# A change to a kernel

A Trainium2 kernel in raw Bass. Each change is traced through the code before it is run; then its result is given, and at the end why.

## The inputs

From the reference program:

~~~python
kernel_name = 'mk_conv_attn_hybrid_d2_conv_nhwc512_r4_e9dcb6'
~~~

The reference program's inputs, by name, type and shape:

~~~text
x: float32 [8, 48, 48, 128]
L0_conv_W_in: float32 [128, 512]
L0_conv_conv_k: float32 [3, 3, 1, 256]
L0_conv_W_xproj: float32 [256, 40]
L0_conv_W_dt: float32 [8, 256]
L0_conv_b_dt: float32 [256]
L0_conv_A_log: float32 [16]
L0_conv_Dskip: float32 [256]
L0_conv_W_dtN: float32 [256, 16]
L0_conv_b_dtN: float32 [16]
L0_conv_ln_g: float32 [256]
L0_conv_ln_b: float32 [256]
L0_conv_W_out: float32 [256, 128]
L0_conv_b_out: float32 [128]
L1_attn_norm_gamma: float32 [128]
L1_attn_w_qkv: float32 [384, 128]
L1_attn_w_out: float32 [128, 128]
L1_attn_out_gamma: float32 [128]
L1_ffn_Wg: float32 [128, 8]
L1_ffn_W1: float32 [8, 128, 384]
L1_ffn_W2: float32 [8, 384, 128]
L1_ffn_W3: float32 [8, 128, 384]
L1_ffn_b3: float32 [8, 384]
~~~

## The kernel

This version passes the check below. Parts that the changes do not touch are left out, as marked.

~~~python
from contextlib import ExitStack
import numpy as np
import concourse.bass as bass
from concourse import mybir
ALU = mybir.AluOpType
ACT = mybir.ActivationFunctionType
AX = mybir.AxisListType
# ... lines 8 to 13 stand in the diff
DI, NS, RK = 256, 16, 8
HV = DI // P
T = 384
ROWS = T // W
NC = L // T
TT = T // P
NT = L // P
JB = P // NS
NB = DI // JB
QD = 4
NH, DH = 8, 16
# ... lines 25 to 37 stand in the diff
    idx = np.arange(P)
    group = (idx[:, None] // 4 == idx[None, :] // 4).astype(np.float32) / 4
    heads = (idx[:, None] // DH == idx[None, :] // DH).astype(np.float32)
    mean = np.full((P, P), 1.0 / DI, np.float32)
# ... lines 42 to 50 stand in the diff
    with ExitStack() as ctx:
        def sb(name, shape, dt=F32):
            return ctx.enter_context(nc.sbuf_tensor(name, shape, dt))
# ... lines 54 to 60 stand in the diff
        w_z = sb("w_z", [P, DI])
        w_xp = sb("w_xp", [P, HV, RK + 2 * NS])
# ... lines 63 to 65 left out
        w_out = sb("w_out", [P, HV, D])
        b_out, ones = sb("b_out", [1, D]), sb("ones", [1, P])
        vecs = sb("vecs", [P, 16])
        w_qkv = sb("w_qkv", [P, 3 * D])
# ... lines 70 to 77 stand in the diff
        gx = sb("gx", [P, H + 2, W + 2])
        t1 = sb("t1", [P, NT, D])
        big_t = sb("big_t", [P, L])
        big_k = sb("big_k", [P, L])
        big_u = sb("big_u", [P, NT, D])
        qv = sb("qv", [P, 2, NT, D])
# ... lines 84 to 107 left out
        st = sb("st", [P, NT, 6])
        mv = sb("mv", [P, NT, 2])
        r1, r2, nb = (sb(n, [P, NT]) for n in ("r1", "r2", "nb"))
# ... lines 111 to 117 stand in the diff
        ps_dt, ps_x, ps_y, ps_conv = (psum(n) for n in ("ps_dt", "ps_x", "ps_y", "ps_conv"))
        ps_main, ps_h, ps_g, ps_sum = (psum(n) for n in ("ps_main", "ps_h", "ps_g", "ps_sum"))
        class Next:
            def __init__(self, j):
                self.j = j
        class Sem:
            def __init__(self, name, per, unit=1, first=0):
                self.sem = ctx.enter_context(nc.semaphore(name))
                self.per, self.unit, self.first = per, unit, first
            def at(self, i, k):
                if isinstance(i, Next):
                    return i.j * (self.per * self.unit) + (self.first + (self.per + k) * self.unit)
                return i * (self.per * self.unit) + (self.first + k * self.unit)
        banks = [ps_main, ps_h, ps_g, ps_sum]
        MAIN, HB, GB, SB = range(4)
# ... lines 133 to 135 left out
            scan_uses += [f"{name}{c + dc}" for name, n, dc in BESIDE if 0 <= c + dc < NC]
# ... lines 137 to 149 stand in the diff
            aux_of[name] = (b, aux_per[b])
            aux_per[b] += 1
        bank_names = ("main", "h", "g", "sum")
        aux_full = [Sem(f"{bank_names[b]}_full", aux_per[b]) for b in range(4)]
        aux_free = [Sem(f"{bank_names[b]}_free", aux_per[b], first=1) for b in range(4)]
        def aux(name):
            return banks[aux_of[name][0]]
        def free(i, name):
            b, k = aux_of[name]
            return aux_free[b].sem, aux_free[b].at(i, k)
        def full(i, name):
            b, k = aux_of[name]
            return aux_full[b].sem, aux_full[b].at(i, k + 1)
        def read(i, name):
            b, k = aux_of[name]
            return aux_free[b].sem, aux_free[b].at(i, k + 1)
        def fills(name):
            return aux_full[aux_of[name][0]].sem
        def frees(name):
            return aux_free[aux_of[name][0]].sem
# ... lines 170 to 176 left out
        SC = NB * NC
        s_const = Sem("s_const", 0)
        s_half = Sem("s_half", 0)
        s_clear, s_setup, s_rate = Sem("s_clear", 0), Sem("s_setup", 0), Sem("s_rate", 0)
# ... lines 181 to 189 left out
        s_dtread = Sem("s_dtread", SC, first=1)
        s_xrep = Sem("s_xrep", SC)
        s_xread = Sem("s_xread", SC, first=1)
# ... lines 193 to 202 left out
        s_xc = Sem("s_xc", 2 * NC, first=1)
        s_gn = Sem("s_gn", 2)
# ... lines 205 to 212 stand in the diff
        s_qexp = Sem("s_qexp", 1)
        s_q = Sem("s_q", 1)
        s_top, s_topexp = Sem("s_top", 1), Sem("s_topexp", 1)
        act_step, act_post = Sem("act_step", ACT_STEPS[0]), Sem("act_post", ACT_STEPS[1])
# ... lines 217 to 244 stand in the diff
                (state[:, 0:6, :].rearrange("p s t -> p (s t)"), a["conv_k"].broadcast_to([P, 9 * DI])),
                (w_xp[:, :, :], a["w_xp"].rearrange("(h p) n -> p h n", p=P)),
                (w_dtn[:, :, :], a["w_dtn"].rearrange("(h p) n -> p h n", p=P)),
                (w_dt[:, :], a["w_dt"]),
# ... lines 249 to 255 stand in the diff
            n_const = 16 * len(loads)
            def stack(i, c, k):
                s_full, dst_of = ((s_xstack, x_stack), (s_dtstack, dt_stack))[k]
                sp.wait_ge(s_lo.sem, s_lo.at(i, 2 * c + k + 1))
                for part in range(PARTS):
# ... lines 261 to 285 stand in the diff
            image(None, B - 1)
        @block.gpsimd
        def _(pool):
# ... lines 289 to 296 stand in the diff
                        k = NB * c + n
                        pool.wait_ge(s_state.sem, s_state.at(i, k + 1))
# ... lines 299 to 307 stand in the diff
            pe.wait_ge(s_clear.sem, N_CLEAR)
            pe.wait_ge(s_setup.sem, N_SETUP)
            def transposes(i, names, src):
                for g, name in enumerate(names):
                    pe.wait_ge(*free(i, name))
                    for k in range(TT):
                        ins = pe.transpose(aux(name)[:, P * k:P * k + P], src(TT * g + k), eye[:, :])
                    ins.then_inc(fills(name), 1)
# ... lines 316 to 318 left out
            def group_norm(i):
                for k, name in enumerate(("gm", "gv")):
                    pe.wait_ge(*free(i, name))
                    pe.wait_ge(s_gn.sem, s_gn.at(i, k + 1))
                    pe.matmul(aux(name)[:, 0:1], group[:, :], gmv[:, 2 * k:2 * k + 1], start=True, stop=True).then_inc(fills(name), 1)
            def halves(i, name, lhs, rhs, rows=P, inputs=()):
                pe.wait_ge(*free(i, name))
                for x in other_bank(name, *inputs):
                    pe.wait_ge(*read(i, x))
                for hf in range(HV):
                    ins = pe.matmul(aux(name)[0:rows, 0:T], lhs[:, hf, :], rhs[:, hf, :], start=hf == 0, stop=hf == HV - 1)
                ins.then_inc(fills(name), 1)
            def conv(i, c, hf, tap):
                if tap == 0:
                    pe.wait_ge(s_xc.sem, s_xc.at(i, 2 * c + hf))
# ... lines 334 to 398 left out
            def finish(i, c, name):
# ... lines 400 to 407 left out
                if name != "out":
                    src = y if name == "mean" else y_sq
# ... lines 410 to 443 left out
            def attend_context(i):
# ... lines 445 to 451 left out
                ins.then_inc(fills("ctx"), 1)
                pe.wait_ge(*free(i, "ctx2"))
                for x in other_bank("ctx2", "ctx"):
                    pe.wait_ge(*read(i, x))
                pe.matmul(aux("ctx2")[:, 0:D], ctx_t[:, :], w_proj[:, :], start=True, stop=True).then_inc(fills("ctx2"), 1)
            def attend_out(i):
                pe.wait_ge(s_q.sem, s_q.at(i, 1))
                transposes(i, [f"qT{g}" for g in range(NC)], lambda k: qv[:, 0, k, :])
                for g in range(NC):
                    name = f"ao{g}"
                    pe.wait_ge(*free(i, name))
                    for x in other_bank(name, "ctx2", f"qT{g}"):
                        pe.wait_ge(*read(i, x))
# ... lines 465 to 467 left out
                    ins.then_inc(fills(name), 1)
            def route(i):
                for g in range(NC):
                    name = f"uT{g}"
                    pe.wait_ge(s_xn.sem, s_xn.at(i, 2 * NC + g + 1))
                    pe.wait_ge(*free(i, name))
                    for k in range(TT):
                        ins = pe.transpose(aux(name)[:, P * k:P * k + P], big_u[:, TT * g + k, :], eye[:, :])
                    ins.then_inc(fills(name), 1)
                pe.wait_ge(*free(i, "logit"))
                for x in other_bank("logit", *(f"uT{g}" for g in range(NC))):
                    pe.wait_ge(*read(i, x))
# ... lines 480 to 503 stand in the diff
                    for tap in range(9):
                        conv(i, c, hf, tap)
            def first(i, lo, hi):
# ... lines 507 to 526 left out
            with pe.Fori(0, B - 1) as j:
# ... lines 528 to 533 left out
                first(i, 0, 6)
                attend_out(j)
                convs(i, 1)
# ... lines 537 to 560 stand in the diff
            act.wait_ge(s_rate.sem, 2)
# ... lines 562 to 566 left out
            def tie(j, ins):
                count[1] += 1
                ins.then_inc(act_post.sem, 1)
                act.wait_ge(act_post.sem, act_post.at(j, count[1]))
# ... lines 571 to 574 left out
            def evacuate(i, name, dst, src, func=ACT.Copy, **kw):
                act.wait_ge(*full(i, name))
                act.activation(dst, src, func, **kw).then_inc(frees(name), 1)
            roots = [0]
            def root(j, buf):
# ... lines 580 to 582 left out
                act.activation(buf, buf, ACT.Exp, scale=-0.5).then_inc(s_root.sem, 1)
            def load(i):
                logs()
                act.wait_ge(aux_free[MAIN].sem, aux_free[MAIN].at(i, 0))
                image = i.j + 1 if isinstance(i, Next) else i
                rows = a["x"][bass.ds(image, 1)].rearrange("o (k p) d -> p (o k) d", p=P)
# ... lines 589 to 595 stand in the diff
                    evacuate(i, f"xT{g}", gx[:, 1 + ROWS * g:1 + ROWS * g + ROWS, 1:1 + W],
                             aux(f"xT{g}")[:, 0:T].rearrange("p (r w) -> p r w", w=W))
            def group_norm(i):
                group_var = gmv[:, 5:6]
                act.wait_ge(*read(i, "gv"))
                link(i, act.activation(group_var, group_var, ACT.Ln))
                act.activation(group_var, group_var, ACT.Exp, scale=-0.5).then_inc(s_groot.sem, 1)
            def copy_conv(i, c, hf):
# ... lines 604 to 606 left out
                act.activation(xc[:, c % 3, hf, :], ps_conv[:, 0:T], ACT.Copy).then_inc(s_xc.sem, 1)
            def copy_C(i, c):
                if c >= 2:
                    act.wait_ge(s_prod.sem, s_prod.at(i, NB * (c - 1)))
                evacuate(i, f"C{c}", c_rep[:, c % 2, :], aux(f"C{c}")[:, 0:T])
            def copy_B(i, c):
                if c >= 1:
                    act.wait_ge(*read(i, f"dtN{c - 1}"))
# ... lines 615 to 621 left out
            def softplus(i, c, k):
                if k == 0:
                    act.wait_ge(*read(i, f"dt1{c}"))
# ... lines 625 to 634 left out
            def first_part(i, c, k):
# ... lines 636 to 642 left out
                src = dt if k else xc[:, c % 3]
# ... lines 644 to 684 left out
            def finish(i, c, n):
# ... lines 686 to 688 left out
                    inverse_root(i, c, n - 11)
# ... lines 690 to 701 stand in the diff
                    act.wait_ge(s_dtrep.sem, s_dtrep.at(i, k + 1))
                    if k >= 2:
                        act.wait_ge(s_state.sem, s_state.at(i, k - 1))
                    act.activation(decay[:, n % 2, :], ps_dt[:, 0:T], ACT.Exp, scale=decay_rate).then_inc(s_dtread.sem, 1)
# ... lines 706 to 719 left out
            def normalise(i, k, src, dst):
                act.wait_ge(s_coef.sem, s_coef.at(i, k + 1))
                for g in range(NC):
                    for t in range(TT * g, TT * g + TT):
                        ins = act.activation(dst[:, t, :], src[:, t, :], ACT.Identity, bias=nb[:, t:t + 1], scale=r1[:, t:t + 1])
                    ins.then_inc(s_xn.sem, 1)
# ... lines 726 to 729 left out
            def attend_project(i):
# ... lines 731 to 734 left out
                act.wait_ge(s_out.sem, s_out.at(i, 0))
# ... lines 736 to 738 left out
            def attend_context(i):
                for g in (NC - 3, NC - 2, NC - 1):
                    act.wait_ge(*read(i, f"kT{g}"))
                act.wait_ge(s_kmax.sem, s_kmax.at(i, 1))
                act.activation(big_k[:, :], big_k[:, :], ACT.Exp, bias=k_col[:, 0:1], accum_out=k_col[:, 1:2]).then_inc(s_kexp.sem, 1)
                act.wait_ge(s_qsub.sem, s_qsub.at(i, 1))
                act.activation(qv[:, 0], qv[:, 0], ACT.Exp).then_inc(s_qexp.sem, 1)
# ... lines 746 to 752 left out
            def attend_norm(i):
                root(i, r1[:, :])
                ao = big_k[:, :].rearrange("p (k d) -> p k d", d=D)
                normalise(i, 1, ao, ao)
            def route(i):
                root(i, r1[:, :])
                normalise(i, 2, acc, big_u)
                for g in range(NC):
# ... lines 761 to 766 stand in the diff
            def first(i, lo, hi):
# ... lines 768 to 786 left out
            with act.Fori(0, B - 1) as j:
# ... lines 788 to 796 left out
                first(i, 0, 6)
# ... lines 798 to 800 left out
                first(i, 6, 13)
# ... lines 802 to 810 stand in the diff
            count[:], roots[0] = (0, 0), 0
# ... lines 812 to 814 left out
            attend_context(j)
# ... lines 816 to 823 stand in the diff
        @block.vector
        def _(dve):
            dve.wait_ge(s_const.sem, n_const)
            for k, (dst, src) in enumerate(((w_b, w_xp[:, :, RK:RK + NS]), (w_c, w_xp[:, :, RK + NS:RK + 2 * NS]), (w_n, w_dtn[:, :, :]))):
                for hf in range(HV):
                    dve.tensor_copy(dst[:, hf, :].rearrange("p (n j) -> p n j", j=JB),
                                    src[:, hf, :].unsqueeze(2).broadcast_to([P, NS, JB])).then_inc(s_setup.sem, 1)
            taps = state[:, 0:6, :].rearrange("p s t -> p (s t)").rearrange("p (k d) -> p k d", d=DI)
            for tap in range(9):
                dve.tensor_tensor(w_conv[:, tap, :], y[:, 0, 0:DI], taps[:, tap, :], ALU.mult).then_inc(s_setup.sem, 1)
            dve.tensor_scalar(w_qkv[:, :], w_qkv[:, :], norm_gamma, None, ALU.mult).then_inc(s_setup.sem, 1)
            dve.tensor_copy(copy[:, :, :].rearrange("p (s b) m -> p s (b m)", s=2), prod[0:32 * PARTS, 0:2, 0:256]).then_inc(s_setup.sem, 1)
            dve.wait_ge(s_clear.sem, N_CLEAR)
            dve.wait_ge(s_setup.sem, N_SETUP)
            dve.tensor_scalar(vecs[:, 4:8], vecs[:, 4:8], 0.5, None, ALU.mult).then_inc(s_half.sem, 1)
# ... lines 839 to 843 left out
            def tie(j, ins):
                count[1] += 1
                ins.then_inc(dve_post.sem, 1)
                dve.wait_ge(dve_post.sem, dve_post.at(j, count[1]))
            def turn(i):
                for g in range(NC):
                    dve.wait_ge(*read(i, f"xT{g}"))
# ... lines 851 to 876 left out
            def project(i, c, n):
                if n in (2, 14):
                    k = 0 if n == 2 else 1
                    src = dt if k else xc[:, c % 3]
# ... lines 881 to 990 left out
            def attend_context(i):
# ... lines 992 to 1005 left out
                dve.tensor_tensor(q, q, q_max[:, :].unsqueeze(2).broadcast_to([P, NT * NH, DH]), ALU.mult).then_inc(s_q.sem, 1)
                dve.wait_ge(*full(i, "ctx"))
                dve.tensor_tensor(ctx_t[:, :], aux("ctx")[:, 0:D], heads[:, :], ALU.mult).then_inc(frees("ctx"), 1)
                dve.wait_ge(*full(i, "ctx2"))
                dve.tensor_scalar(ctx_o[:, :], aux("ctx2")[:, 0:D], k_col[:, 3:4], DH ** -0.5, ALU.mult, ALU.mult).then_inc(frees("ctx2"), 1)
            def attend_norm(i):
                for g in (NC - 3, NC - 2, NC - 1):
                    dve.wait_ge(*read(i, f"ao{g}"))
                ao = big_k[:, :].rearrange("p (k d) -> p k d", d=D)
                stats(i, 1, ao)
                dve.wait_ge(s_xn.sem, s_xn.at(i, 2 * NC))
                tie(i, dve.tensor_tensor(ao, ao, out_gamma[:, :].unsqueeze(1).broadcast_to([P, NT, D]), ALU.mult))
                tie(i, dve.tensor_tensor(acc, t1[:, :, :], ao, ALU.add))
            def route(i):
                stats(i, 2, acc)
                dve.wait_ge(*full(i, "logit"))
                dve.tensor_copy(logit[:, :, :].rearrange("p k e -> p (k e)"), aux("logit")[:, 0:NT * NE])
                for t in range(NT):
                    ins = dve.max(top[:, t, :], aux("logit")[:, NE * t:NE * t + NE])
                ins.then_inc(frees("logit"), 1)
                dve.wait_ge(*read(i, "logit"))
                dve.tensor_tensor(gw[:, 0, :], top[:, :, 1], top[:, :, 0], ALU.subtract).then_inc(s_top.sem, 1)
                for t in range(NT):
                    ins = dve.max_index(where[:, t, :], top[:, t, :], logit[:, t, :])
                tie(i, ins)
                tie(i, dve.tensor_copy(place[:, :, :], where[:, :, :]))
                dve.wait_ge(s_topexp.sem, s_topexp.at(i, 1))
                tie(i, dve.tensor_scalar(gw[:, 1, :], gw[:, 0, :], 1.0, None, ALU.add))
# ... lines 1034 to 1065 stand in the diff
            def scans(i, j):
                for c in range(NC):
                    scan(i, c, j)
                for n in range(NB):
# ... lines 1070 to 1075 left out
            with dve.Fori(0, B - 1) as j:
# ... lines 1077 to 1082 left out
                first(i, 0, 6)
                attend_norm(j)
# ... lines 1085 to 1092 stand in the diff
            count[:], roots[0] = (0, 0), 0
            attend_start(j)
# ... lines 1095 to 1104 stand in the diff
    from concourse import mybir as _mybir
    from concourse.bass_utils import run_bass_kernel_spmd as _run
    v = {k: _np.asarray(x) for k, x in v.items()}
    s, t, f = "L0_conv_", "L1_attn_", "L1_ffn_"
    halves = lambda x: x.reshape(HV, P).T
    states = lambda x: _np.repeat(x, JB).reshape(P, 1)
    arrays = {
        "x": v["x"].reshape(B, L, D), "w_in": v[s + "W_in"], "conv_k": v[s + "conv_k"].reshape(1, 9 * DI),
        "w_xp": v[s + "W_xproj"], "w_dt": v[s + "W_dt"], "w_dtn": v[s + "W_dtN"], "w_out": v[s + "W_out"],
        "b_out": v[s + "b_out"].reshape(1, D),
        "vecs": _np.concatenate([halves(v[s + "b_dt"]), halves(v[s + "Dskip"]), halves(v[s + "ln_g"]), halves(v[s + "ln_b"]),
# ... lines 1116 to 1123 stand in the diff
    given, aps = {}, {}
    for name in _ORDER:
        x = _np.ascontiguousarray(arrays[name])
# ... lines 1127 to 1132 left out
~~~

## The check

Each version is built for the chip and then run in the instruction-level simulator with its race detector on. The run must end, and the outputs must be finite and agree with the reference within bounds. A version can fail by a data race, a semaphore race, a deadlock, NaN or inf, wrong values, a read of memory that it has not written, or a refusal by the build. The simulator fills memory that was never written with NaN and refuses most reads of bytes that still belong to an earlier tile.

## Change 1, to the kernel above

~~~diff
--- before.py
+++ after.py
@@ -8,6 +8,7 @@
 F32 = mybir.dt.float32
 BF16 = mybir.dt.bfloat16
 U32 = mybir.dt.uint32
+I32 = mybir.dt.int32
 P = 128
 B, H, W, D = 8, 48, 48, 128
 L = H * W
@@ -25,13 +26,17 @@
 NE, F = 8, 384
 MF = F // P
 PARTS = 3
-N_CLEAR, N_SETUP = 3, 17
-ACT_STEPS, DVE_STEPS = (13,4), (63,45)
+N_CLEAR, N_SETUP = 4, 17
+ACT_STEPS, DVE_STEPS = (13,4), (63,58)
 BESIDE = (("dtr", 0, 1), ("dt0", 2, 1), ("dt1", 4, 1), ("mean", 7, -1), ("var", 10, -1), ("B", 12, 1), ("dtN", 14, 1),
           ("C", 16, 1), ("out", 18, -1), ("z0", 20, 1), ("z1", 24, 1))
 CONV_AT = (1, 12)
 FOLD_LAG = 3
-GROUP = 4
+TOP = 2
+NU = (TOP * L + NE * (P - 1)) // P
+NSC = TOP * NT
+TILE0, TILE_STEP, GATHER0 = NSC + 4, 3, 174
+WS = 3
 HS = 8
 def constants():
     eye = np.eye(P, dtype=np.float32)
@@ -42,9 +47,12 @@
     r = np.arange(32 * PARTS) % 32
     copy = np.stack([(r[:, None] == JB * b + idx[None, :] % JB) for b in range(4)], 1)
     fold = np.stack([(JB * b + idx[:, None] % JB == np.arange(32)[None, :]) for b in range(4)], 1)
-    iota = np.broadcast_to(np.arange(NE, dtype=np.float32), (P, NE))
+    iota = np.broadcast_to(np.arange(NU, dtype=np.float32), (P, NU))
+    before = (idx[:, None] < idx[None, :]).astype(np.float32)
+    running = np.broadcast_to(np.tile((np.arange(NT) > 0).astype(np.float32), NE), (P, NE * NT))
     return {
-        "eye": eye, "group": group, "heads": heads, "mean": mean, "iota": np.ascontiguousarray(iota),
+        "eye": eye, "group": group, "heads": heads, "mean": mean, "iota": np.ascontiguousarray(iota), "before": before,
+        "full": np.ones((P, P), np.float32), "running": np.ascontiguousarray(running),
         "copy": np.ascontiguousarray(copy.astype(np.float32)), "fold": np.ascontiguousarray(fold.astype(np.float32)),
     }
 def build(nc, a):
@@ -54,7 +62,8 @@
         def psum(name):
             return ctx.enter_context(nc.psum_tensor(name, [P, 512], F32))
         eye, group, heads, mean = (sb(n, [P, P]) for n in ("eye", "group", "heads", "mean"))
-        iota = sb("iota", [P, NE])
+        before, full_ones = sb("before", [P, P]), sb("full_ones", [P, P])
+        iota, running = sb("iota", [P, NU]), sb("running", [P, NE, NT])
         fold = sb("fold", [P, 4, 32])
         copy = sb("copy", [32 * PARTS, 4, P], BF16)
         w_conv = sb("w_conv", [P, 9, DI])
@@ -70,8 +79,7 @@
         w_proj = sb("w_proj", [P, D])
         out_gamma = sb("out_gamma", [P, D])
         w_gate = sb("w_gate", [P, NE])
-        b3 = sb("b3", [P, NE, MF])
-        w1, w3, w2 = (sb(n, [P, 2, F]) for n in ("w1", "w3", "w2"))
+        w_exp = sb("w_exp", [P, WS, 3 * F + MF])
         b_dt, d_skip, ln_g, ln_b = (vecs[:, 2 * k:2 * k + 2] for k in range(4))
         b_dtn, decay_rate, eps_ln, norm_gamma = (vecs[:, k:k + 1] for k in (8, 9, 10, 11))
         x_tok = sb("x_tok", [P, NT, D])
@@ -111,7 +119,13 @@
         q_max, q_sum = sb("q_max", [P, NT * NH]), sb("q_sum", [P, NT * NH])
         k_col = sb("k_col", [P, 4])
         ctx_t, ctx_o = sb("ctx_t", [P, D]), sb("ctx_o", [P, D])
-        logit, top, gate, pick = (sb(n, [P, NT, NE]) for n in ("logit", "top", "gate", "pick"))
+        logit, top = (sb(n, [P, NT, NE]) for n in ("logit", "top"))
+        each = [big_k[:, NE * NT * k:NE * NT * (k + 1)].rearrange("p (e t) -> p e t", e=NE) for k in range(7)]
+        chosen, (both_of, upto, earlier, rank, picked) = each[0:TOP], each[TOP:]
+        tally = sb("tally", [P, 4, NE])
+        owner = big_k[:, NE * NT * 7:NE * NT * 7 + NU * NE].rearrange("p (u e) -> p u e", e=NE)
+        tile_expert, expert_of = sb("tile_expert", [P, NU]), sb("expert_of", [P, NU], I32)
+        pos, row_of = sb("pos", [P, TOP, NT]), sb("row_of", [P, NSC], I32)
         where = sb("where", [P, NT, NE], U32)
         place = sb("place", [P, NT, NE])
         gw = sb("gw", [P, 4, NT])
@@ -137,13 +151,12 @@
         scan_uses += [f"{name}{NC - 1}" for name, n, dc in BESIDE if dc == -1]
         attn_uses = [f"xnT{g}" for g in range(NC)] + [f"kT{g}" for g in range(NC)] + [f"qv{g}" for g in range(NT // 2)]
         attn_uses += [f"ek{g}" for g in range(NC)] + ["ctx", "ctx2"] + [f"qT{g}" for g in range(NC)]
-        attn_uses += [f"ao{g}" for g in range(NC)] + [f"uT{g}" for g in range(NC)] + ["logit"]
-        MO = NE * NC * MF
+        attn_uses += [f"ao{g}" for g in range(NC)] + [f"uT{g}" for g in range(NC)] + ["logit", "rank"]
         placed = [(name, MAIN) for name in scan_uses]
         placed += [(name, (HB, GB, SB)[n % 3]) for n, name in enumerate(attn_uses)]
-        for u in range(MO):
-            placed += [(f"h{u}", HB), (f"g{u}", GB)]
-        placed += [(f"moe{g}", SB) for g in range(NE * NC)]
+        placed += [("T0", HB)]
+        for u in range(NU):
+            placed += [(f"h{u}", HB), (f"g{u}", GB), (f"moe{u}", SB)] + [(f"T{u + 1}", HB)] * (u + 1 < NU)
         aux_of = {}
         aux_per = [0] * 4
         for name, b in placed:
@@ -205,8 +218,14 @@
         s_var = Sem("s_var", 4)
         s_root = Sem("s_root", 4)
         s_groot = Sem("s_groot", 1)
-        s_htanh = Sem("s_htanh", MO)
-        s_gated = Sem("s_gated", MO)
+        s_htanh = Sem("s_htanh", NU)
+        s_sorted = Sem("s_sorted", 2)
+        s_init = Sem("s_init", 0)
+        s_scatter = Sem("s_scatter", NSC, 16)
+        s_uload = Sem("s_uload", NU, 16, first=16)
+        s_ostore = Sem("s_ostore", NU, 16)
+        s_gather = Sem("s_gather", NSC, 16)
+        s_added = Sem("s_added", 1, first=1)
         s_coef = Sem("s_coef", 3)
         s_xn = Sem("s_xn", 3 * NC)
         s_qsub = Sem("s_qsub", 1)
@@ -217,28 +236,32 @@
         dve_step, dve_post = Sem("dve_step", DVE_STEPS[0]), Sem("dve_post", DVE_STEPS[1])
         s_kmax = Sem("s_kmax", 1)
         s_kexp = Sem("s_kexp", 1)
-        s_w = [Sem(f"s_w{b}", NE // 2, 48) for b in range(2)]
+        s_w = [Sem(f"s_w{b}", (NU + WS - 1 - b) // WS, 16) for b in range(WS)]
         s_out = Sem("s_out", 1, 16, first=16)
         acc = qv[:, 0]
-        hidden = qv[:, 1].rearrange("p k d -> p (k d)").rearrange("p (s t) -> p s t", t=T)
-        silu = big_k[:, :].rearrange("p (s t) -> p s t", t=T)
-        HID = L // T
-        SLOTS = SC + GROUP + 1
-        assert GROUP * NE * NC == SC
-        def unit_at(k):
-            return MF * (k // GROUP) + k % GROUP if k < SC and k % GROUP < MF else None
-        def sums_at(k):
-            return k // GROUP - 1 if k % GROUP == GROUP - 1 and k >= GROUP else None
-        def add_at(k):
-            return k // GROUP - 2 if k % GROUP == 0 and k >= 2 * GROUP else None
+        qv_rest = qv[:, 1].rearrange("p k d -> p (k d)").rearrange("p (s t) -> p s t", t=F)
+        HID = 4
+        hidden, silu = qv_rest[:, 0:HID], qv_rest[:, HID:HID + 2]
+        tiles = big_t[:, :].rearrange("p (s d) -> p s d", d=D)
+        UIN = 4
+        u_in, u_t, u_out = tiles[:, 0:UIN], tiles[:, UIN:UIN + 3], tiles[:, UIN + 3:2 * UIN + 3]
+        gathered = (big_u[:, :, :], big_k[:, :].rearrange("p (k d) -> p k d", d=D))
+        rows_in = nc.dram_tensor("rows_in", [NU * P, D], F32, kind="Internal").ap()
+        rows_out = nc.dram_tensor("rows_out", [NU * P, D], F32, kind="Internal").ap()
+        def tile_at(k, shift):
+            u, r = divmod(k - TILE0 - shift, TILE_STEP)
+            return u if r == 0 and 0 <= u < NU else None
+        assert TILE0 + TILE_STEP * NU + 4 <= GATHER0 <= SC
         block = ctx.enter_context(nc.Block())
         n_const = 0
+        N_INIT = 16 * -(-NU // NT)
         @block.sync
         def _(sp):
             nonlocal n_const
             loads = [
                 (eye[:, :], a["eye"]), (group[:, :], a["group"]), (heads[:, :], a["heads"]), (mean[:, :], a["mean"]),
-                (iota[:, :], a["iota"]), (fold[:, :, :], a["fold"]),
+                (iota[:, :], a["iota"]), (before[:, :], a["before"]), (full_ones[:, :], a["full"]),
+                (running[:, :, :], a["running"].rearrange("p (e t) -> p e t", e=NE)), (fold[:, :, :], a["fold"]),
                 (prod[0:32 * PARTS, 0:2, 0:256].rearrange("p s t -> p s t"),
                  a["copy"].rearrange("p (s b) m -> p s (b m)", s=2)),
                 (y[:, 0, 0:DI], a["w_in"][:, 0:DI]), (w_z[:, :], a["w_in"][:, DI:2 * DI]),
@@ -249,7 +272,7 @@
                 (w_out[:, :, :], a["w_out"].rearrange("(h p) n -> p h n", p=P)),
                 (b_out[:, :], a["b_out"]), (vecs[:, 0:10], a["vecs"]), (vecs[:, 11:12], a["norm_gamma"]),
                 (w_qkv[:, :], a["w_qkv"]), (w_proj[:, :], a["w_proj"]), (out_gamma[:, :], a["out_gamma"].broadcast_to([P, D])),
-                (w_gate[:, :], a["w_gate"]), (b3[:, :, :], a["b3"]),
+                (w_gate[:, :], a["w_gate"]),
             ]
             for dst, src in loads:
                 sp.dma_start(dst, src).then_inc(s_const.sem, 16)
@@ -261,25 +284,33 @@
                     for q in range(QD):
                         dst = dst_of[32 * part:32 * part + 32, c % 2].rearrange("p (h q) t -> p h q t", q=QD)[:, :, q, :]
                         sp.dma_start(dst, parts[32 * q:32 * q + 32, part]).then_inc(s_full.sem, 16)
-            def weights(j, e):
-                if e < 2:
-                    sp.wait_ge(aux_free[SB].sem, aux_free[SB].at(j, 0))
-                else:
-                    sp.wait_ge(*read(j, f"moe{NC * (e - 1) - 1}"))
-                for dst, src in ((w1, a["w1"]), (w3, a["w3"])):
-                    sp.dma_start(dst[:, e % 2, :], src[e]).then_inc(s_w[e % 2].sem, 16)
-                sp.dma_start(w2[:, e % 2, :].rearrange("p (m d) -> p m d", m=MF),
-                             a["w2"][e].rearrange("(m p) d -> p m d", p=P)).then_inc(s_w[e % 2].sem, 16)
+            def load_tile(j, u):
+                if u == 0:
+                    sp.wait_ge(s_scatter.sem, s_scatter.at(j, NSC))
+                if u >= UIN:
+                    sp.wait_ge(*full(j, f"T{u - UIN}"))
+                sp.dma_start(u_in[:, u % UIN, :], rows_in[P * u:P * u + P, :]).then_inc(s_uload.sem, 16)
+            def store_tile(j, u):
+                if u == 0:
+                    sp.wait_ge(s_added.sem, s_added.at(j, 0))
+                sp.wait_ge(*read(j, f"moe{u}"))
+                sp.dma_start(rows_out[P * u:P * u + P, :], u_out[:, u % UIN, :]).then_inc(s_ostore.sem, 16)
             def image(i, j):
                 for k in range(-NB, SC):
                     c, n = k // NB + 1, k % NB
-                    if j is not None and k == -NB:
-                        weights(j, 0)
-                        weights(j, 1)
                     if i is not None and c < NC and n in (6, 17):
                         stack(i, c, 0 if n == 6 else 1)
-                    if j is not None and k >= SC // NE and k % (SC // NE) == 6 and k // (SC // NE) + 1 < NE:
-                        weights(j, k // (SC // NE) + 1)
+                    if j is not None:
+                        if tile_at(k, -4) is not None:
+                            load_tile(j, tile_at(k, -4))
+                        if tile_at(k, 4) is not None:
+                            store_tile(j, tile_at(k, 4))
+            sp.wait_ge(s_clear.sem, N_CLEAR)
+            zeros = rows_in.rearrange("(k p) d -> p k d", p=P)
+            for k in range(0, NU, NT):
+                n = min(NT, NU - k)
+                sp.dma_start(zeros[:, k:k + n, :], big_u[:, 0:n, :]).then_inc(s_init.sem, 16)
+            sp.wait_ge(s_init.sem, N_INIT)
             image(0, None)
             with sp.Fori(0, B - 1) as j:
                 image(Next(j), j)
@@ -289,8 +320,27 @@
             pool.memset(gx[:, :, :], 0.0).then_inc(s_clear.sem, 1)
             pool.memset(ones[:, :], 1.0).then_inc(s_clear.sem, 1)
             pool.memset(eps_ln, 1e-5).then_inc(s_clear.sem, 1)
+            pool.memset(big_u[:, :, :], 0.0).then_inc(s_clear.sem, 1)
             pool.wait_ge(s_clear.sem, N_CLEAR)
-            def products(i):
+            pool.wait_ge(s_init.sem, N_INIT)
+            def scatter(j, g):
+                if g == 0:
+                    pool.wait_ge(s_xn.sem, s_xn.at(j, 3 * NC))
+                    pool.wait_ge(s_sorted.sem, s_sorted.at(j, 2))
+                    pool.wait_ge(s_uload.sem, s_uload.at(j, 0))
+                pool.indirect_dma_start(rows_in, bass.IndirectOffsetOnAxis(ap=row_of[:, g:g + 1], axis=0),
+                                        big_u[:, g % NT, :], None).then_inc(s_scatter.sem, 16)
+            def gather(j, g):
+                if g == 0:
+                    pool.wait_ge(s_ostore.sem, s_ostore.at(j, NU))
+                pool.indirect_dma_start(gathered[g // NT][:, g % NT, :], None, rows_out,
+                                        bass.IndirectOffsetOnAxis(ap=row_of[:, g:g + 1], axis=0)).then_inc(s_gather.sem, 16)
+            def experts(j, k):
+                if k < NSC:
+                    scatter(j, k)
+                if 0 <= k - GATHER0 < NSC:
+                    gather(j, k - GATHER0)
+            def products(i, j):
                 for c in range(NC):
                     pool.wait_ge(*read(i, f"C{c}"))
                     for n in range(NB):
@@ -299,9 +349,15 @@
                         if k >= HS:
                             pool.wait_ge(s_fold.sem, s_fold.at(i, (k - HS) // QD + 1))
                         pool.tensor_tensor(prod[:, n % HS, :], state[:, n % HS, :], c_rep[:, c % 2, :], ALU.mult).then_inc(s_prod.sem, 1)
-            products(0)
+                        if j is not None:
+                            experts(j, k)
+            products(0, None)
             with pool.Fori(0, B - 1) as j:
-                products(Next(j))
+                products(Next(j), j)
+                for k in range(SC, GATHER0 + NSC):
+                    experts(j, k)
+            for k in range(GATHER0 + NSC):
+                experts(B - 1, k)
         @block.tensor
         def _(pe):
             pe.wait_ge(s_const.sem, n_const)
@@ -480,24 +536,38 @@
                 for k in range(NT):
                     ins = pe.matmul(aux("logit")[:, NE * k:NE * k + NE], big_t[:, P * k:P * k + P], w_gate[:, :], start=True, stop=True)
                 ins.then_inc(fills("logit"), 1)
+            def sort(i):
+                pe.wait_ge(s_sorted.sem, s_sorted.at(i, 1))
+                pe.wait_ge(*free(i, "rank"))
+                o = aux("rank")[:, 0:NE * NT]
+                pe.matmul(o, before[:, :], both_of[:, :, :], start=True, stop=False)
+                pe.matmul(o, full_ones[:, :], earlier[:, :, :], start=False, stop=True)
+                pe.matmul(aux("rank")[:, NE * NT:NE * NT + NE], full_ones[:, :], upto[:, :, NT - 1],
+                          start=True, stop=True).then_inc(fills("rank"), 1)
             def experts(j, k):
-                u, s = unit_at(k), sums_at(k)
+                u = tile_at(k, 0)
                 if u is not None:
-                    e, g, m = u // (NC * MF), u // MF % NC, u % MF
-                    if u % (NC * MF) == 0:
-                        pe.wait_ge(s_w[e % 2].sem, s_w[e % 2].at(j, e // 2 + 1))
-                    for name, w in ((f"h{u}", w1), (f"g{u}", w3)):
+                    pe.wait_ge(*read(j, f"T{u}"))
+                    pe.wait_ge(s_w[u % WS].sem, s_w[u % WS].at(j, u // WS + 1))
+                    for name, o in ((f"h{u}", 0), (f"g{u}", F)):
                         pe.wait_ge(*free(j, name))
-                        pe.matmul(aux(name)[:, 0:T], w[:, e % 2, P * m:P * m + P], big_t[:, T * g:T * g + T],
-                                  start=True, stop=True).then_inc(fills(name), 1)
-                if s is not None:
-                    e, name = s // NC, f"moe{s}"
+                        for m in range(MF):
+                            ins = pe.matmul(aux(name)[:, P * m:P * m + P], w_exp[:, u % WS, o + P * m:o + P * m + P],
+                                            u_t[:, u % 3, :], start=True, stop=True)
+                        ins.then_inc(fills(name), 1)
+                u = tile_at(k, -2)
+                if u is not None:
+                    pe.wait_ge(s_uload.sem, s_uload.at(j, u + 1))
+                    pe.wait_ge(*free(j, f"T{u}"))
+                    pe.transpose(aux(f"T{u}")[:, 0:P], u_in[:, u % UIN, :], eye[:, :]).then_inc(fills(f"T{u}"), 1)
+                u = tile_at(k, 2)
+                if u is not None:
+                    name = f"moe{u}"
                     pe.wait_ge(*free(j, name))
-                    pe.wait_ge(*read(j, f"g{MF * s + MF - 1}"))
-                    for t in range(TT):
-                        for m in range(MF):
-                            ins = pe.matmul(aux(name)[:, P * t:P * t + P], hidden[:, (MF * s + m) % HID, P * t:P * t + P],
-                                            w2[:, e % 2, P * m:P * m + P], start=m == 0, stop=m == MF - 1)
+                    pe.wait_ge(*read(j, f"g{u}"))
+                    for m in range(MF):
+                        ins = pe.matmul(aux(name)[:, 0:P], hidden[:, u % HID, P * m:P * m + P],
+                                        w_exp[:, u % WS, 2 * F + P * m:2 * F + P * m + P], start=m == 0, stop=m == MF - 1)
                     ins.then_inc(fills(name), 1)
             def convs(i, c):
                 for hf in range(HV):
@@ -537,24 +607,25 @@
                 first(i, 6, 13)
                 route(j)
                 first(i, 13, NB)
+                sort(j)
                 scans(i, j)
-                for k in range(SC, SLOTS):
-                    experts(j, k)
             j = B - 1
             attend_project(j)
             attend_context(j)
             attend_out(j)
             route(j)
-            for k in range(SLOTS):
+            sort(j)
+            for k in range(SC):
                 experts(j, k)
         @block.scalar
         def _(act):
-            for s in (*aux_free, s_dtread, s_xread, s_xc, s_out):
+            for s in (s_uload, s_added, *aux_free, s_dtread, s_xread, s_xc, s_out):
                 act.sem_inc(s.sem, s.first)
             act.wait_ge(s_const.sem, n_const)
             act.wait_ge(s_clear.sem, N_CLEAR)
             act.wait_ge(s_setup.sem, N_SETUP)
             act.wait_ge(s_half.sem, 1)
+            act.wait_ge(s_init.sem, N_INIT)
             act.activation(y_rs[:, 0:1], decay_rate, ACT.Exp).then_inc(s_rate.sem, 1)
             act.wait_ge(s_rate.sem, 1)
             act.activation(decay_rate, y_rs[:, 0:1], ACT.Copy, scale=-1.0).then_inc(s_rate.sem, 1)
@@ -589,7 +660,7 @@
                 for c in range(NC):
                     act.dma_start(x_tok[:, TT * c:TT * c + TT, :], rows[:, TT * c:TT * c + TT, :]).then_inc(s_x.sem, 16)
             def store(j):
-                act.wait_ge(aux_free[SB].sem, aux_free[SB].at(j, aux_per[SB]))
+                act.wait_ge(s_added.sem, s_added.at(j, 1))
                 act.dma_start(a["out"][bass.ds(j, 1)].rearrange("o (k p) d -> p (o k) d", p=P), acc).then_inc(s_out.sem, 16)
             def turn(i):
                 for g in range(NC):
@@ -690,12 +761,28 @@
                 if n == 14:
                     affine(i, c)
             def experts(j, k):
-                u = unit_at(k)
+                u = tile_at(k, -5)
                 if u is not None:
+                    e = act.value_load(expert_of[0:1, u:u + 1], min_val=0, max_val=NE - 1)
+                    if u < WS:
+                        act.wait_ge(aux_free[SB].sem, aux_free[SB].at(j, 0))
+                    else:
+                        act.wait_ge(*full(j, f"moe{u - WS}"))
+                    act.dma_start(w_exp[:, u % WS, :], a["w_exp"][bass.ds(e, 1)].rearrange("o p f -> p (o f)")).then_inc(s_w[u % WS].sem, 16)
+                u = tile_at(k, 0)
+                if u is not None:
+                    act.wait_ge(*full(j, f"h{u}"))
                     if u >= 2:
                         act.wait_ge(*read(j, f"g{u - 2}"))
-                    act.wait_ge(*full(j, f"h{u}"))
-                    act.activation(silu[:, u % 2, :], aux(f"h{u}")[:, 0:T], ACT.Tanh, scale=0.5).then_inc(s_htanh.sem, 1)
+                    act.activation(silu[:, u % 2, :], aux(f"h{u}")[:, 0:F], ACT.Tanh, scale=0.5).then_inc(s_htanh.sem, 1)
+                u = tile_at(k, -1)
+                if u is not None:
+                    evacuate(j, f"T{u}", u_t[:, u % 3, :], aux(f"T{u}")[:, 0:P])
+                u = tile_at(k, 3)
+                if u is not None:
+                    if u >= UIN:
+                        act.wait_ge(s_ostore.sem, s_ostore.at(j, u - UIN + 1))
+                    evacuate(j, f"moe{u}", u_out[:, u % UIN, :], aux(f"moe{u}")[:, 0:P])
             def scan(i, c, j):
                 for n in range(NB):
                     k = NB * c + n
@@ -761,6 +848,8 @@
                     evacuate(i, f"uT{g}", big_t[:, T * g:T * g + T], aux(f"uT{g}")[:, 0:T])
                 act.wait_ge(s_top.sem, s_top.at(i, 1))
                 act.activation(gw[:, 0, :], gw[:, 0, :], ACT.Exp).then_inc(s_topexp.sem, 1)
+            def sort(i):
+                act.wait_ge(s_sorted.sem, s_sorted.at(i, 2))
             def convs(i, c):
                 for hf in range(HV):
                     copy_conv(i, c, hf)
@@ -802,9 +891,8 @@
                 route(j)
                 tanhs()
                 first(i, 13, NB)
+                sort(j)
                 scans(i, j)
-                for k in range(SC, SLOTS):
-                    experts(j, k)
                 store(j)
             assert count == [ACT_STEPS[0], ACT_STEPS[1]], count
             j = B - 1
@@ -816,8 +904,9 @@
             attend_out(j)
             attend_norm(j)
             route(j)
+            sort(j)
             tanhs()
-            for k in range(SLOTS):
+            for k in range(SC):
                 experts(j, k)
             store(j)
             act.wait_ge(s_out.sem, 16 * (B + 1))
@@ -1034,32 +1123,59 @@
                 tie(i, dve.reciprocal(gw[:, 2, :], gw[:, 1, :]))
                 tie(i, dve.tensor_scalar(gw[:, 2, :], gw[:, 2, :], 0.5, None, ALU.mult))
                 tie(i, dve.tensor_tensor(gw[:, 3, :], gw[:, 2, :], gw[:, 0, :], ALU.mult))
-                for k, dst in enumerate((gate, pick)):
-                    tie(i, dve.tensor_tensor(dst[:, :, :], place[:, :, k:k + 1].broadcast_to([P, NT, NE]),
-                                              iota[:, :].unsqueeze(1).broadcast_to([P, NT, NE]), ALU.is_equal))
-                    tie(i, dve.tensor_tensor(dst[:, :, :], dst[:, :, :], gw[:, 2 + k, :].unsqueeze(2).broadcast_to([P, NT, NE]), ALU.mult))
-                tie(i, dve.tensor_tensor(gate[:, :, :], gate[:, :, :], pick[:, :, :], ALU.add))
+                for k in range(TOP):
+                    ins = dve.tensor_tensor(chosen[k], place[:, :, k].unsqueeze(1).broadcast_to([P, NE, NT]),
+                                            iota[:, 0:NE].unsqueeze(2).broadcast_to([P, NE, NT]), ALU.is_equal)
+                    tie(i, ins)
+                tie(i, dve.tensor_tensor(both_of[:, :, :], chosen[0], chosen[1], ALU.add))
+                flat = lambda v: v[:, :, :].rearrange("p e t -> p (e t)")
+                tie(i, dve.tensor_tensor_scan(flat(upto), flat(running), flat(both_of), 0.0, ALU.mult, ALU.add))
+                dve.tensor_tensor(earlier[:, :, :], upto[:, :, :], both_of[:, :, :], ALU.subtract).then_inc(s_sorted.sem, 1)
+            def sort(i):
+                dve.wait_ge(*full(i, "rank"))
+                tie(i, dve.tensor_copy(tally[:, 0, :], aux("rank")[:, NE * NT:NE * NT + NE]))
+                tie(i, dve.tensor_scalar(tally[:, 3, :], tally[:, 0, :], 1.0 / P, None, ALU.mult))
+                tie(i, dve.tensor_tensor(picked[:, :, :], tally[:, 3, :].unsqueeze(2).broadcast_to([P, NE, NT]),
+                                         iota[:, 0:NT].unsqueeze(1).broadcast_to([P, NE, NT]), ALU.is_gt))
+                tie(i, dve.tensor_reduce(tally[:, 1, :], picked[:, :, :], AX.X, ALU.add))
+                tie(i, dve.tensor_tensor_scan(tally[:, 2, :], full_ones[:, 0:NE], tally[:, 1, :], 0.0, ALU.mult, ALU.add))
+                tie(i, dve.tensor_tensor(tally[:, 3, :], tally[:, 2, :], tally[:, 1, :], ALU.subtract))
+                tie(i, dve.tensor_scalar(tally[:, 3, :], tally[:, 3, :], float(P), None, ALU.mult))
+                dve.tensor_tensor(rank[:, :, :], aux("rank")[:, 0:NE * NT].rearrange("p (e t) -> p e t", e=NE),
+                                  tally[:, 3, :].unsqueeze(2).broadcast_to([P, NE, NT]), ALU.add).then_inc(frees("rank"), 1)
+                dve.wait_ge(*read(i, "rank"))
+                for k in range(TOP):
+                    tie(i, dve.tensor_tensor(picked[:, :, :], chosen[k], rank[:, :, :], ALU.mult))
+                    tie(i, dve.tensor_reduce(pos[:, k, :], picked[:, :, :].rearrange("p e t -> p t e"), AX.X, ALU.add))
+                tie(i, dve.tensor_copy(row_of[:, :], pos[:, :, :].rearrange("p k t -> p (k t)")))
+                tie(i, dve.tensor_tensor(owner[:, :, :], iota[:, :].unsqueeze(2).broadcast_to([P, NU, NE]),
+                                         tally[:, 2, :].unsqueeze(1).broadcast_to([P, NU, NE]), ALU.is_ge))
+                tie(i, dve.tensor_reduce(tile_expert[:, :], owner[:, :, :], AX.X, ALU.add))
+                dve.tensor_scalar(expert_of[:, :], tile_expert[:, :], float(NE - 1), None, ALU.min).then_inc(s_sorted.sem, 1)
             def experts(j, k):
-                u, s = unit_at(k), add_at(k)
+                u = tile_at(k, 0)
                 if u is not None:
-                    e, m = u // (NC * MF), u % MF
                     dve.wait_ge(s_htanh.sem, s_htanh.at(j, u + 1))
-                    dve.scalar_tensor_tensor(out=silu[:, u % 2, :], in0=silu[:, u % 2, :], scalar=1.0, in1=aux(f"h{u}")[:, 0:T],
+                    dve.scalar_tensor_tensor(out=silu[:, u % 2, :], in0=silu[:, u % 2, :], scalar=1.0, in1=aux(f"h{u}")[:, 0:F],
                                              op0=ALU.add, op1=ALU.mult).then_inc(frees(f"h{u}"), 1)
                     dve.wait_ge(*full(j, f"g{u}"))
                     dve.wait_ge(*read(j, f"h{u}"))
                     if u >= HID:
-                        dve.wait_ge(*full(j, f"moe{u // MF - HID // MF}"))
-                    dve.scalar_tensor_tensor(out=hidden[:, u % HID, :], in0=aux(f"g{u}")[:, 0:T], scalar=b3[:, e, m:m + 1],
-                                             in1=silu[:, u % 2, :], op0=ALU.add, op1=ALU.mult).then_inc(frees(f"g{u}"), 1)
-                if s is not None:
-                    e, g, name = s // NC, s % NC, f"moe{s}"
-                    dve.wait_ge(*full(j, name))
-                    for n in range(TT):
-                        t = TT * g + n
-                        ins = dve.scalar_tensor_tensor(out=acc[:, t, :], in0=aux(name)[:, P * n:P * n + P], scalar=gate[:, t, e:e + 1],
-                                                       in1=acc[:, t, :], op0=ALU.mult, op1=ALU.add)
-                    ins.then_inc(frees(name), 1)
+                        dve.wait_ge(*full(j, f"moe{u - HID}"))
+                    for m in range(MF):
+                        o = slice(P * m, P * m + P)
+                        ins = dve.scalar_tensor_tensor(out=hidden[:, u % HID, o], in0=aux(f"g{u}")[:, o],
+                                                       scalar=w_exp[:, u % WS, 3 * F + m:3 * F + m + 1],
+                                                       in1=silu[:, u % 2, o], op0=ALU.add, op1=ALU.mult)
+                    ins.then_inc(frees(f"g{u}"), 1)
+                g = k - GATHER0 - 2
+                if 0 <= g < NSC:
+                    n, t = g // NT, g % NT
+                    dve.wait_ge(s_gather.sem, s_gather.at(j, g + 1))
+                    ins = dve.scalar_tensor_tensor(out=acc[:, t, :], in0=gathered[n][:, t, :], scalar=gw[:, 2 + n, t:t + 1],
+                                                   in1=acc[:, t, :], op0=ALU.mult, op1=ALU.add)
+                    if g == NSC - 1:
+                        ins.then_inc(s_added.sem, 1)
             def first(i, lo, hi):
                 for n in range(lo, hi):
                     project(i, 0, n)
@@ -1085,8 +1201,9 @@
                 first(i, 6, 13)
                 route(j)
                 first(i, 13, NB)
+                sort(j)
                 scans(i, j)
-                for k in range(SC, SLOTS):
+                for k in range(SC, GATHER0 + NSC + 2):
                     experts(j, k)
             assert count == [DVE_STEPS[0], DVE_STEPS[1]], count
             j = B - 1
@@ -1095,10 +1212,11 @@
             attend_context(j)
             attend_norm(j)
             route(j)
-            for k in range(SLOTS):
+            sort(j)
+            for k in range(GATHER0 + NSC + 2):
                 experts(j, k)
 _ORDER = ["x", "w_in", "conv_k", "w_xp", "w_dt", "w_dtn", "w_out", "b_out", "vecs", "norm_gamma", "w_qkv", "w_proj",
-          "out_gamma", "w_gate", "w1", "w2", "w3", "b3", "eye", "group", "heads", "mean", "iota", "copy", "fold"]
+          "out_gamma", "w_gate", "w_exp", "before", "full", "running", "eye", "group", "heads", "mean", "iota", "copy", "fold"]
 def kernel(**v):
     import numpy as _np
     import concourse.bacc as _bacc
@@ -1116,8 +1234,8 @@
                                  states(v[s + "b_dtN"]), states(v[s + "A_log"])], axis=1),
         "norm_gamma": v[t + "norm_gamma"].reshape(P, 1), "w_qkv": v[t + "w_qkv"].T, "w_proj": v[t + "w_out"].T,
         "out_gamma": v[t + "out_gamma"].reshape(1, D), "w_gate": v[f + "Wg"],
-        "w1": v[f + "W1"], "w2": v[f + "W2"], "w3": v[f + "W3"],
-        "b3": v[f + "b3"].reshape(NE, MF, P).transpose(2, 0, 1),
+        "w_exp": _np.concatenate([v[f + "W1"], v[f + "W3"], v[f + "W2"].reshape(NE, MF, P, D).transpose(0, 2, 1, 3).reshape(NE, P, F),
+                                  v[f + "b3"].reshape(NE, MF, P).transpose(0, 2, 1)], axis=2),
         **constants(),
     }
     nc = _bacc.Bacc("TRN2", target_bir_lowering=False, num_devices=1, dynamic_dma_scratch_size=4096)
~~~

### Trace

1. Hunks in order.
- Header: `N_CLEAR` 4, DVE post steps 58, and new `TOP`, `NU`, `NSC`, `TILE0`, `GATHER0`, `WS`.
- Constants: `before`, `full`, `running`, wider `iota`.
- SBUF: `b3`, `w1/w3/w2`, `gate`, `pick` go; `w_exp`, `tally`, `row_of`, `expert_of` arrive, plus views of `big_k` (`each`, `owner`).
- Banks: `rank`, `T{u}`, and `h/g/moe` per tile.
- Semaphores: `s_sorted`, `s_init`, `s_scatter`, `s_uload`, `s_ostore`, `s_gather`, `s_added`, and `s_w` by `WS`.
- Queues: SP loads and stores tiles; Pool scatters and gathers; PE, ACT and DVE get `sort` and tile `experts`. The host packs `w_exp`.

2. Numbers. NT=18, NC=6, NB=32 and SC=192. NU = (4608 + 1016)//128 = 43, the largest possible sum of the eight ceilings, so no row goes past tile 42. NSC=36 and TILE0=40. The assertion gives 40+129+4 = 173 <= 174 <= 192. `each` takes 7*144 = 1008 columns and `owner` 344 more, 1352 of 2304. `qv_rest` has 2304/384 = 6 slots, four hidden and two silu. The tiles of `big_t` use 11 of 18.

3. Is the DVE count 58 right? `route` loses five ties and gains four. `sort` has seven ties before the rank add, four in the k loop, then `row_of`, `owner` and `tile_expert`: 14. 45-5+18 = 58, which matches.

4. Is the sorting arithmetic sound? `running` is 0 at t=0 of each expert, so the scan restarts per expert; `earlier` excludes the current column. `before` gives counts of lower partitions and `full_ones` gives all partitions of earlier columns. The third matmul starts again in the same bank at columns 144:152. The Trainium skill's PSUM page states that such a start clears bits, not data, and the first group is finished by then, so nothing is lost. The ceiling comes from `n/128 > t` for t<18, and the largest expert has 2304/128 = 18. `expert_of` is clamped to 7. The positions are integers below 5504, so the int32 copy is exact.

5. Does the bank order match the PE's issue order? `rank` has index 48, 48%3=0, hence HB, followed by T0, h0, T1, h1. On PE, T{u} is at 38+3u, h{u} at 40+3u and moe{u} at 42+3u: T0 38, h0 40, T1 41, h1 43, T2 44. This agrees. ACT copies T{u} at 39+3u and moe at 43+3u. The last store is at 44+126 = 170, before the gather at 174.

6. Memory that is not written? Unused rows of `rows_in` get zeros: Pool clears `big_u`, SP waits `s_clear` 4, and three DMAs cover 18+18+7 tiles; `N_INIT` is 48. All 43 tiles of `rows_out` are stored before any gather, since Pool waits `s_ostore.at(j, NU)`. That full-total wait is sound.

7. Weight slots: ACT loads tile u into slot u%3 after `full moe{u-3}`. PE issued that moe after `read g{u-3}`, so DVE has finished with the bias columns too. Each slot has its own semaphore `s_w[u % WS]`, and the next load into the slot follows a consumer that waited for the earlier one. Each wait has one possible source of increments. This closes.

8. Now `s_uload`: one semaphore, unit 16, for four slots. The writer is `sp.dma_start(u_in[:, u % UIN, :], ...).then_inc(s_uload.sem, 16)`; the reader is PE, `pe.wait_ge(s_uload.sem, s_uload.at(j, u + 1))`. Can two loads be in flight? For u=0 SP waits on the scatters, for u=4 and up on `full T{u-4}`. Loads 1, 2 and 3 have no wait in `load_tile`. In the tail, `image(None, B - 1)` has no stack either, so slots 36, 39 and 42 issue loads 0, 1 and 2 one after another; the first store stands only at slot 44.

9. What does PE's wait for tile 0 prove? Relative to the image's base, ACT's initial 16 stands, so the threshold is 32. Load 0 contributes 16 and load 1 another 16. The DMA page of the Trainium skill says that one DMA runs on up to 16 engines that each post +1 independently, and that two DMAs in flight sharing a semaphore let such a threshold pass before the first has landed. Ten increments of load 0 and six of load 1 give 32. Does a shared SP queue close it? The same page says completion is not FIFO per issuing engine, so it does not. PE can transpose `u_in[:, 0, :]` while six engines still write it. A middle trip, u=20, has loads up to 23 permitted ahead, and the same question stays open.

10. `s_ostore` has the same form. ACT waits `s_ostore.at(j, u - UIN + 1)` before overwriting `u_out`. At u=4 the threshold is one store, while stores 1 to 3 may be in flight, as SP waits for no earlier store between them.

11. `s_gather` is the broadest. Pool issues 36 indirect DMAs, with a wait only at g=0; DVE waits `s_gather.at(j, g + 1)` for each and reads `gathered[n][:, t, :]`. At g=0 the threshold of 16 can be met partly by gathers 1 and 2. In the final image nothing stands between the gathers on Pool. `s_scatter` is different: its only wait is for all 36, so it is sound.

12. Remaining places. Reuse of `big_u`, `big_k` and `big_t` by the next image: `store` on ACT waits `s_added`, whose last increment follows all gathers. The scatter of the next image waits `s_uload.at(j, 0)`, all previous loads. Scatters have distinct row indices. Pool at 174 waits for stores that need slots up to 170 only, so no cycle appears. SBUF grows by about 6 KB; the total cannot be formed from the printed lines.

13. Weighing. The values and the order of banks come out right. The open fault is that `s_uload`, `s_ostore` and `s_gather` are counted per DMA while several DMAs on one semaphore are in flight. The first met is PE's wait on `s_uload`, which increments of different loads can meet. A checker that treats a queue's completions as ordered would let it through; otherwise a semaphore race is the expected report, with a data race on `u_in` as its consequence.

Verdict before the run: it fails with a semaphore race (chance of passing: 30 in 100).

### Result

The version failed with a semaphore race.

~~~text
SemaphoreRace: SP (I-325) increments semaphore 147:s_uload from 32 to 48 and is not ordered after PE (I-5378)'s wait for it >= 32, which can be met by SP (I-309) (incremented it to 32) and also by this update: on hardware the wait may pass after either.
~~~

## Trying a fix

Steps 8 and 9 found this fault: `I-309` and `I-325` are neighbouring `load_tile` DMAs, and PE's `I-5378` waits for 32, the setup's 16 plus one load. Per-slot counters close it. `s_ostore` and `s_gather` (steps 10 and 11) need the same.

~~~diff
--- before.py
+++ after.py
@@ -37,5 +37,5 @@
 NSC = TOP * NT
 TILE0, TILE_STEP, GATHER0 = NSC + 4, 3, 174
-WS = 3
+WS, UIN = 3, 4
 HS = 8
 def constants():
@@ -223,8 +223,8 @@
         s_init = Sem("s_init", 0)
         s_scatter = Sem("s_scatter", NSC, 16)
-        s_uload = Sem("s_uload", NU, 16, first=16)
-        s_ostore = Sem("s_ostore", NU, 16)
-        s_gather = Sem("s_gather", NSC, 16)
-        s_added = Sem("s_added", 1, first=1)
+        s_uload = [Sem(f"s_uload{b}", (NU + UIN - 1 - b) // UIN, 16, first=16) for b in range(UIN)]
+        s_ostore = [Sem(f"s_ostore{b}", (NU + UIN - 1 - b) // UIN, 16) for b in range(UIN)]
+        s_gather = [Sem(f"s_gather{b}", (NSC + UIN - 1 - b) // UIN, 16) for b in range(UIN)]
+        s_added = Sem("s_added", 2, first=1)
         s_coef = Sem("s_coef", 3)
         s_xn = Sem("s_xn", 3 * NC)
@@ -244,5 +244,4 @@
         hidden, silu = qv_rest[:, 0:HID], qv_rest[:, HID:HID + 2]
         tiles = big_t[:, :].rearrange("p (s d) -> p s d", d=D)
-        UIN = 4
         u_in, u_t, u_out = tiles[:, 0:UIN], tiles[:, UIN:UIN + 3], tiles[:, UIN + 3:2 * UIN + 3]
         gathered = (big_u[:, :, :], big_k[:, :].rearrange("p (k d) -> p k d", d=D))
@@ -290,10 +289,10 @@
                 if u >= UIN:
                     sp.wait_ge(*full(j, f"T{u - UIN}"))
-                sp.dma_start(u_in[:, u % UIN, :], rows_in[P * u:P * u + P, :]).then_inc(s_uload.sem, 16)
+                sp.dma_start(u_in[:, u % UIN, :], rows_in[P * u:P * u + P, :]).then_inc(s_uload[u % UIN].sem, 16)
             def store_tile(j, u):
                 if u == 0:
                     sp.wait_ge(s_added.sem, s_added.at(j, 0))
                 sp.wait_ge(*read(j, f"moe{u}"))
-                sp.dma_start(rows_out[P * u:P * u + P, :], u_out[:, u % UIN, :]).then_inc(s_ostore.sem, 16)
+                sp.dma_start(rows_out[P * u:P * u + P, :], u_out[:, u % UIN, :]).then_inc(s_ostore[u % UIN].sem, 16)
             def image(i, j):
                 for k in range(-NB, SC):
@@ -328,12 +327,16 @@
                     pool.wait_ge(s_xn.sem, s_xn.at(j, 3 * NC))
                     pool.wait_ge(s_sorted.sem, s_sorted.at(j, 2))
-                    pool.wait_ge(s_uload.sem, s_uload.at(j, 0))
+                    for s in s_uload:
+                        pool.wait_ge(s.sem, s.at(j, 0))
                 pool.indirect_dma_start(rows_in, bass.IndirectOffsetOnAxis(ap=row_of[:, g:g + 1], axis=0),
                                         big_u[:, g % NT, :], None).then_inc(s_scatter.sem, 16)
             def gather(j, g):
                 if g == 0:
-                    pool.wait_ge(s_ostore.sem, s_ostore.at(j, NU))
+                    for s in s_ostore:
+                        pool.wait_ge(s.sem, s.at(j, s.per))
+                if g >= UIN:
+                    pool.wait_ge(s_gather[g % UIN].sem, s_gather[g % UIN].at(j, g // UIN))
                 pool.indirect_dma_start(gathered[g // NT][:, g % NT, :], None, rows_out,
-                                        bass.IndirectOffsetOnAxis(ap=row_of[:, g:g + 1], axis=0)).then_inc(s_gather.sem, 16)
+                                        bass.IndirectOffsetOnAxis(ap=row_of[:, g:g + 1], axis=0)).then_inc(s_gather[g % UIN].sem, 16)
             def experts(j, k):
                 if k < NSC:
@@ -558,5 +561,5 @@
                 u = tile_at(k, -2)
                 if u is not None:
-                    pe.wait_ge(s_uload.sem, s_uload.at(j, u + 1))
+                    pe.wait_ge(s_uload[u % UIN].sem, s_uload[u % UIN].at(j, u // UIN + 1))
                     pe.wait_ge(*free(j, f"T{u}"))
                     pe.transpose(aux(f"T{u}")[:, 0:P], u_in[:, u % UIN, :], eye[:, :]).then_inc(fills(f"T{u}"), 1)
@@ -620,5 +623,5 @@
         @block.scalar
         def _(act):
-            for s in (s_uload, s_added, *aux_free, s_dtread, s_xread, s_xc, s_out):
+            for s in (*s_uload, s_added, *aux_free, s_dtread, s_xread, s_xc, s_out):
                 act.sem_inc(s.sem, s.first)
             act.wait_ge(s_const.sem, n_const)
@@ -661,5 +664,5 @@
                     act.dma_start(x_tok[:, TT * c:TT * c + TT, :], rows[:, TT * c:TT * c + TT, :]).then_inc(s_x.sem, 16)
             def store(j):
-                act.wait_ge(s_added.sem, s_added.at(j, 1))
+                act.wait_ge(s_added.sem, s_added.at(j, 2))
                 act.dma_start(a["out"][bass.ds(j, 1)].rearrange("o (k p) d -> p (o k) d", p=P), acc).then_inc(s_out.sem, 16)
             def turn(i):
@@ -782,5 +785,5 @@
                 if u is not None:
                     if u >= UIN:
-                        act.wait_ge(s_ostore.sem, s_ostore.at(j, u - UIN + 1))
+                        act.wait_ge(s_ostore[u % UIN].sem, s_ostore[u % UIN].at(j, u // UIN))
                     evacuate(j, f"moe{u}", u_out[:, u % UIN, :], aux(f"moe{u}")[:, 0:P])
             def scan(i, c, j):
@@ -1172,8 +1175,10 @@
                 if 0 <= g < NSC:
                     n, t = g // NT, g % NT
-                    dve.wait_ge(s_gather.sem, s_gather.at(j, g + 1))
+                    dve.wait_ge(s_gather[g % UIN].sem, s_gather[g % UIN].at(j, g // UIN + 1))
+                    if g == NT:
+                        dve.wait_ge(s_added.sem, s_added.at(j, 1))
                     ins = dve.scalar_tensor_tensor(out=acc[:, t, :], in0=gathered[n][:, t, :], scalar=gw[:, 2 + n, t:t + 1],
                                                    in1=acc[:, t, :], op0=ALU.mult, op1=ALU.add)
-                    if g == NSC - 1:
+                    if t == NT - 1:
                         ins.then_inc(s_added.sem, 1)
             def first(i, lo, hi):
~~~

Each load or store is issued after its slot's previous count was waited for, and Pool waits for gather g-4 before gather g; that wait needs nothing from DVE, so it adds no cycle. Nine more semaphores are needed, and their total cannot be formed from the printed lines. `s_added` now also steps between the two rounds of adds, because DVE otherwise rereads `acc` with no wait on itself. Left-out reuse of `big_t` or `big_k` may still hide a race. Chance of passing: 70 in 100.

The patched version passed the check.

The run confirms that slot counters clear the reported race; the patched version was not run on a chip. The patch cures the fault in `s_uload`, `s_ostore` and `s_gather`. It gives up an overlap: Pool keeps at most four gathers in flight. Whether the check needs the extra `s_added` step, or would have reported `s_ostore` and `s_gather`, no run tested alone. The printed lines show no further place to mend.

## Why change 1 failed

The deciding rule is on the Trainium skill's DMA page: each engine posts its own +1, so with two DMAs in flight on one semaphore a partial count can be reached before the first has landed. A chip is harmed too: PE could transpose a partly loaded tile.

Before the change each `s_w` wait counted the full 48 of one expert's three DMAs, and `weights` first waited for the last `moe` read of the expert two earlier.

The trace in hindsight. The forecast before the run was right. Steps 8 and 9 decided it. The message belongs to the first trip of the `Fori`, though, not to the tail `image(None, B - 1)` that step 8 takes: a threshold of 32 is image 0's. There a `stack` stands at slot 38, between loads 0 and 1, and its `s_lo` wait did not order them.

Step 9 is false in "has loads up to 23 permitted ahead": load 23 stands at slot 105, after store 20 at slot 104, and that store waits for `moe20`, which follows the transpose of tile 20. Load 22 at slot 102 is held as well, by store 19 at slot 101: that store waits for `moe19`, which PE issues at slot 99, after tile 20's transpose at slot 98. Only load 21, at slot 99, can run ahead.

The result settles the doubt in step 13 whether the checker treats a queue's completions as ordered: for the increments of these two loads on `s_uload` it does not. The `s_ostore` and `s_gather` faults of steps 10 and 11 were not run on their own; the patched version has neither. The trace did not examine DVE's second pass over `acc`, where the patched version adds a wait on `s_added` at `g == NT`; whether its absence would fail was not run.

To carry over. When several DMAs are put on one semaphore, check for each wait whether the increment of a DMA that it did not count is ordered after that wait, or after the increments that it counted; it races when it is ordered after neither. Either keep one DMA in flight per semaphore, or wait only for the full total of a group and hold the next group's DMAs until that total has arrived.
